# A change to a kernel

A Trainium2 kernel in Tile. Each change is traced through the code before it is run; then its result is given, and at the end why.

## The inputs

From the reference program:

~~~python
kernel_name = 'mk_seq_preln_d2_jaxref_r8_4417a1'
~~~

The reference program's inputs, by name, type and shape:

~~~text
L0_attn_x: float32 [2, 1024, 128]
L0_attn_ln1_g: float32 [2, 128]
L0_attn_ln1_b: float32 [2, 128]
L0_attn_ln2_g: float32 [2, 128]
L0_attn_ln2_b: float32 [2, 128]
L0_attn_wq: float32 [2, 128, 128]
L0_attn_bq: float32 [2, 128]
L0_attn_wk: float32 [2, 128, 128]
L0_attn_bk: float32 [2, 128]
L0_attn_wv: float32 [2, 128, 128]
L0_attn_bv: float32 [2, 128]
L0_attn_wo: float32 [2, 128, 128]
L0_attn_w1: float32 [2, 128, 512]
L0_attn_b1: float32 [2, 512]
L0_attn_w2: float32 [2, 512, 128]
L0_ffn_wqkv: float32 [2, 128, 1536]
L0_ffn_q_scale: float32 [2, 64]
L0_ffn_k_scale: float32 [2, 64]
L0_ffn_wo: float32 [2, 512, 128]
L0_ffn_ln_g: float32 [2, 128]
L0_ffn_ln_b: float32 [2, 128]
L0_ffn_w1: float32 [2, 128, 682]
L0_ffn_b1: float32 [2, 682]
L0_ffn_w2: float32 [2, 341, 128]
L0_ffn_b2: float32 [2, 128]
L1_attn_qkv_w: float32 [128, 384]
L1_attn_qkv_b: float32 [384]
L1_attn_rq_w: float32 [128, 32]
L1_attn_rq_b: float32 [32]
L1_attn_rkv_w: float32 [128, 64]
L1_attn_rkv_b: float32 [64]
L1_attn_rout_w: float32 [32, 128]
L1_attn_rout_b: float32 [128]
L1_attn_out_w: float32 [128, 128]
L1_attn_out_b: float32 [128]
L1_attn_gl_w: float32 [8, 1]
L1_attn_gr_w: float32 [8, 1]
L1_ffn_Wr: float32 [128, 64]
L1_ffn_br: float32 [64]
L1_ffn_Wup: float32 [64, 128, 32]
L1_ffn_bup: float32 [64, 32]
L1_ffn_Wgate: float32 [64, 128, 32]
L1_ffn_bgate: float32 [64, 32]
L1_ffn_Wdown: float32 [64, 32, 128]
L1_ffn_bdown: float32 [64, 128]
~~~

## The kernel

This version passes the check below. Parts that the changes do not touch are left out, as marked.

~~~python
import math
from contextlib import ExitStack
import numpy as np
import concourse.bass as bass
import concourse.tile as tile
from concourse import mybir
from concourse._compat import with_exitstack
from concourse.masks import make_identity
F32 = mybir.dt.float32
BF16 = mybir.dt.bfloat16
AF = mybir.ActivationFunctionType
ALU = mybir.AluOpType
AX = mybir.AxisListType
P = 128
D = 128
S = 1024
NB = 2
MT = S // P
NT = NB * MT
NL = 2
# ... lines 21 to 23 left out
_COLS = {}
_ROWS = {}
def _lay(table, entries):
    at = 0
# ... lines 28 to 31 left out
NCOL = _lay(
# ... lines 33 to 40 left out
NROW = _lay(
# ... lines 42 to 49 left out
_SM = {}
# ... lines 51 to 54 left out
class K:
    def col(self, name, i=0, n=P):
        at, _ = _COLS[name]
        return self.cols[:n, at + i : at + i + 1]
    def row(self, name, i=0, n=None):
        at, size = _ROWS[name]
        return self.rows[:, at + i : at + i + (n or size)]
    def sm(self, name, i=0, n=1):
        at, _ = _SM[name]
        return self.small_c[:, at + i : at + i + n]
    def big(self):
        return self.ps_big.tile([P, 1024], F32, tag="big", name=self.name("big"))
    def tr(self):
        return self.ps_tr.tile([P, 512], F32, tag="tr", name=self.name("tr"))
    def mm(self):
        return self.ps_mm.tile([P, 512], F32, tag="mm", name=self.name("mm"))
    def name(self, base):
        self.n += 1
        return f"{base}{self.n}"
def layer_norm(k, pool, src, dst, n):
    nc = k.nc
    st = pool.tile([P, n, 6], F32, tag="ln_st", name=k.name("ln_st"))
    mv = pool.tile([P, n, 2], F32, tag="ln_mv", name=k.name("ln_mv"))
    rs = pool.tile([P, n], F32, tag="ln_rs", name=k.name("ln_rs"))
    for i in range(n):
        nc.vector.bn_stats(st[:, i, :], src[:, i, :])
        nc.vector.bn_aggr(mv[:, i, :], st[:, i, :])
    nc.scalar.activation(rs, mv[:, :, 1], AF.Sqrt, bias=k.eps)
    nc.vector.reciprocal(rs, rs)
    for i in range(n):
        nc.vector.tensor_scalar(
            dst[:, i, :], src[:, i, :], mv[:, i, 0:1], rs[:, i : i + 1], ALU.subtract, ALU.mult
        )
def to_features(k, src, dst, n, g=None, b=None):
    nc = k.nc
    for j in range(0, n, 4):
        ps = k.tr()
        for i in range(4):
            nc.tensor.transpose(ps[:, i * P : (i + 1) * P], src[:, j + i, :], k.ident)
        cut = dst[:, j * P : (j + 4) * P]
        if g is None:
            nc.scalar.copy(cut, ps)
        else:
            nc.scalar.activation(cut, ps, AF.Identity, bias=b, scale=g)
# ... lines 99 to 113 left out
def norm_tiles(k, pool, src, dst, n):
    nc = k.nc
    st = pool.tile([P, n, 6], F32, tag="ln_st", name=k.name("ln_st"))
    mv = pool.tile([P, n, 2], F32, tag="ln_mv", name=k.name("ln_mv"))
    rs = pool.tile([P, n], F32, tag="ln_rs", name=k.name("ln_rs"))
    for i in range(n):
        nc.vector.bn_stats(st[:, i, :], src[:, i, :])
        nc.vector.bn_aggr(mv[:, i, :], st[:, i, :])
    nc.gpsimd.tensor_scalar(rs, mv[:, :, 1], 1e-5, None, ALU.add)
    nc.gpsimd.tensor_tensor(rs, rs, k.mhalf[:, :n], ALU.pow)
    mn = pool.tile([P, n], F32, tag="ln_mn", name=k.name("ln_mn"))
    nc.gpsimd.tensor_scalar(mn, mv[:, :, 0], -1.0, None, ALU.mult)
    for i in range(n):
        nc.gpsimd.tensor_scalar(
            dst[:, i, :], src[:, i, :], mn[:, i : i + 1], rs[:, i : i + 1], ALU.add, ALU.mult
        )
# ... lines 130 to 137 left out
class BlockA:
    def __init__(self, k, es):
        nc = k.nc
        self.k = k
        self.p1 = es.enter_context(k.tc.tile_pool(name="a1", bufs=1))
        self.p2 = es.enter_context(k.tc.tile_pool(name="a2", bufs=2))
        self.p3 = es.enter_context(k.tc.tile_pool(name="a3", bufs=3))
        p1 = self.p1
        self.b1s = p1.tile([P, 8], F32, name="b1s")
        at = _COLS["a_b1"][0]
        nc.vector.tensor_scalar(self.b1s, k.cols[:, at : at + 8], 0.851, None, ALU.mult)
        self.bks = p1.tile([P, 2], F32, name="bks")
        at = _COLS["a_bk"][0]
        nc.vector.tensor_scalar(self.bks, k.cols[:, at : at + 2], 0.125, None, ALU.mult)
        self.last = lambda: None
        self.q, self.kk, self.v = [], [], []
        for b in range(NB):
            self.q.append(p1.tile([P, S], F32, name=f"q{b}"))
            self.kk.append(p1.tile([P, S], F32, name=f"kk{b}"))
            self.v.append(p1.tile([P, MT, D], F32, name=f"v{b}"))
    def x(self, b):
        return self.k.xi[:, b * MT : (b + 1) * MT]
    def features(self, b, g, bias):
        k = self.k
        x = self.x(b)
        xn = self.p2.tile([P, MT, D], F32, tag="xn", name=k.name("xn"))
        hT = self.p2.tile([P, S], F32, tag="hT", name=k.name("hT"))
        def half(j):
# ... lines 166 to 169 left out
    def prep(self, l, b):
        k, nc = self.k, self.k.nc
        hT, steps = self.features(b, k.col("a_g1", l), k.col("a_b1n", l))
        q, kk, v = self.q[b], self.kk[b], self.v[b]
        bv = k.row("a_bv", l * D, D)[:, None, :].to_broadcast([P, 4, D])
        def keys(j):
            cut = slice(j * 512, (j + 1) * 512)
# ... lines 177 to 181 left out
        def queries(j):
            cut = slice(j * 512, (j + 1) * 512)
# ... lines 184 to 202 left out
    def core(self, l, b, st):
        k, nc = self.k, self.k.nc
        q, kk, v = self.q[b], self.kk[b], self.v[b]
        def score(qt):
            s = k.ps_a.tile([P, 2, S], F32, tag="s", name=k.name("s"))
            for j in range(2):
                for h in range(2):
                    rows = slice(h * 64, (h + 1) * 64)
                    cut = slice(j * 512, (j + 1) * 512)
# ... lines 212 to 226 left out
        def value(qt):
# ... lines 228 to 244 left out
            cut = slice(qt % 4 * P, qt % 4 * P + P)
# ... lines 246 to 251 left out
        def project(g):
# ... lines 253 to 256 left out
            for t in range(4):
                for h in range(2):
                    rows = slice(h * 64, (h + 1) * 64)
# ... lines 260 to 263 left out
            rs = self.p3.tile([P, 2, 4], F32, tag="rs", name=k.name("rs"))
# ... lines 265 to 279 left out
    def mlp(self, l, b):
# ... lines 281 to 283 left out
        hid = self.p1.tile([P, 4, S], F32, tag="hid", name=k.name("hid"))
        def up(c, j):
            i = l * 4 + c
            cut = slice(j * 512, (j + 1) * 512)
            ps = k.mm()
            nc.tensor.matmul(
                ps, k.a_w1[:, l, c * P : (c + 1) * P], hT[:, cut], start=True, stop=True
            )
            sg = self.p2.tile([P, 512], F32, tag="sg", name=k.name("sg"))
            k.table_user = nc.scalar.activation(
                sg, ps, AF.Tanh, bias=self.b1s[:, i : i + 1], scale=0.851
            ).ins
            nc.gpsimd.tensor_scalar(sg, sg, 0.5, 0.5, ALU.mult, ALU.add)
            nc.vector.scalar_tensor_tensor(
                hid[:, c, cut], ps, k.col("a_b1", i), sg, ALU.add, ALU.mult
            )
        def down(j):
            ps = k.tr()
            for i in range(4):
                m = j * 4 + i
                for c in range(4):
                    nc.tensor.matmul(
                        ps[:, i * D : (i + 1) * D], hid[:, c, m * P : (m + 1) * P],
                        k.a_w2[:, l, c, :], start=(c == 0), stop=(c == 3),
                    )
            add_tiles(k, x[:, j * 4 : j * 4 + 4], ps)
# ... lines 310 to 316 left out
def stage_a(k, later):
    nc = k.nc
    with ExitStack() as es:
# ... lines 320 to 324 left out
        units = [(l, b, {}) for l in range(NL) for b in range(NB)]
        first(0)
        l, b, st = units[0]
# ... lines 328 to 331 left out
        for i, (l, b, st) in enumerate(units):
# ... lines 333 to 338 left out
        for b in range(NB):
            cut = slice(b * MT, (b + 1) * MT)
# ... lines 341 to 355 left out
class BlockB:
    def __init__(self, k, es):
        nc = k.nc
        self.k = k
        self.p1 = es.enter_context(k.tc.tile_pool(name="b1", bufs=1))
        self.p2 = es.enter_context(k.tc.tile_pool(name="b2", bufs=2))
        self.p3 = es.enter_context(k.tc.tile_pool(name="b3", bufs=3))
        self.since, self.last = [k.table_user], None
        self.v = [[self.p1.tile([P, 8, 65], F32, name=f"v{b}{i}") for i in range(3)] for b in range(NB)]
        self.vs = [[self.p1.tile([P, 8, 65], F32, name=f"vs{b}{i}") for i in range(2)] for b in range(NB)]
        for b in range(NB):
            for t in self.v[b]:
                nc.gpsimd.memset(t[:, :, 64:], 1.0)
        self.tabs = {}
        self.preload()
# ... lines 371 to 378 left out
    def exp_ln(self, out, src, func, scale=1.0):
# ... lines 380 to 384 left out
    def tables(self, l):
# ... lines 386 to 389 left out
        for i, n in enumerate(("b_qks", "b_qksr")):
            dst = self.p2.tile([P, MT, 2, 64], F32, tag=f"tab{i}", name=k.name("tab"))
            for j in range(2):
                sc = k.row(n, (l * 2 + j) * 64, 64)[:, None, :].to_broadcast([P, MT, 64])
# ... lines 394 to 397 left out
    def prep(self, l, b, j, st):
# ... lines 399 to 405 left out
        ps = k.tr()
        for i in range(4):
            nc.tensor.transpose(ps[:, i * P : (i + 1) * P], self.x(b)[:, j * 4 + i, :], k.ident)
        for e in range(2):
            rows = slice(e * 64, e * 64 + 64)
            nc.scalar.copy(st["hT"][rows, j * 512 + e : j * 512 + e + 512], ps[rows])
    def project(self, l, b, m, st):
# ... lines 413 to 416 left out
        for j in range(2):
            cut = slice(j * 512, (j + 1) * 512)
# ... lines 419 to 454 left out
        flat = raw.rearrange("p h d -> p (h d)")
        nc.gpsimd.tensor_tensor(flat, flat, t2.rearrange("p j h d -> p (j h d)"), ALU.add)
        st["flat", m] = flat
    def score(self, l, b, m, st):
        k, nc = self.k, self.k.nc
        flat = st.pop(("flat", m))
        qT = self.p2.tile([P, 4, P], F32, tag="qT", name=k.name("qT"))
        kT = self.p2.tile([P, 4, 192], F32, tag=f"kT{b}", name=k.name("kT"))
# ... lines 463 to 465 left out
            nc.gpsimd.tensor_copy(kT[:, :, :64], st["kT"][:, :, 128:])
        for j in range(2):
            ps = k.tr()
            for c in range(4):
                at = j * 512 + c * P
# ... lines 471 to 478 left out
        for c in range(4):
            for w in range(2):
                for e in range(2):
                    rows = slice(e * 64, (e + 1) * 64)
# ... lines 483 to 487 left out
        nc.vector.tensor_reduce(nm, s4, AX.X, ALU.max, negate=True)
# ... lines 489 to 493 left out
        flat = pr.rearrange("p h t -> p (h t)")
# ... lines 495 to 521 left out
        ps = k.tr()
# ... lines 523 to 526 left out
        ps = k.mm()
# ... lines 528 to 533 left out
    def mlp(self, l, b, j, st):
# ... lines 535 to 537 left out
        ps = k.tr()[:, :256].rearrange("p (i d) -> p i d", d=64)
# ... lines 539 to 549 left out
        nc.scalar.copy(xs[:, :, 64:], ps)
        norm_tiles(k, self.p3, xs, xs, 4)
        h2 = self.p2.tile([P, 512], F32, tag="h2", name=k.name("h2"))
        to_features(k, xs, h2, 4, k.col("b_g", l), k.col("b_b", l))
        b2 = k.row("b_b2", l * D, D)[:, None, :].to_broadcast([P, 4, D])
        nc.gpsimd.tensor_tensor(x[:, t], x[:, t], b2, ALU.add)
        hid = self.p1.tile([P, 3, 512], F32, tag="hid", name=k.name("hid"))
        gelus = []
        for c, (c0, cw) in enumerate(CH):
            ag = (k.mm(), k.tr())
# ... lines 560 to 565 left out
            ins = nc.scalar.activation(
                gl[:cw], ag[1][:cw], AF.Gelu, bias=k.col("b_b1g", l * 3 + c, cw)
            ).ins
            self.after(ins, [self.last] + self.since)
            gelus.append(ins)
            nc.vector.scalar_tensor_tensor(
                hid[:cw, c, :], ag[0][:cw], k.col("b_b1a", l * 3 + c, cw), gl[:cw], ALU.add, ALU.mult
# ... lines 573 to 575 left out
        ps = k.mm()
        for i in range(4):
            for c, (c0, cw) in enumerate(CH):
                nc.tensor.matmul(
                    ps[:, i * D : (i + 1) * D], hid[:cw, c, i * P : (i + 1) * P], k.b_w2[:cw, l, c, :],
# ... lines 581 to 583 left out
    def ticks(self, b):
        k, nc = self.k, self.k.nc
        sts = [{}, {}]
        n = NL * MT
        out = []
        for g in range(n + 4):
            def tick(g=g):
                for at, group in ((g - 2, self.mix), (g - 1, self.score), (g, self.project)):
                    if 0 <= at < n:
                        group(at // MT, b, at % MT, sts[at // MT])
                at = g - 3
                if at >= 0 and at % 4 == 3:
                    l, j = at // MT, at % MT // 4
# ... lines 597 to 599 left out
                    else:
                        cut = slice(b * MT + j * 4, b * MT + j * 4 + 4)
                        nc.gpsimd.tensor_tensor(k.xo[:, cut], k.xo[:, cut], k.xi[:, cut], ALU.add)
            out.append(tick)
        return [lambda j=j: self.prep(0, b, j, sts[0]) for j in range(2)], out
def stage_b(k):
    with ExitStack() as es:
        bl = BlockB(k, es)
        (p0, t0), (p1, t1) = bl.ticks(0), bl.ticks(1)
        for f in p0 + p1:
            f()
        lag = 2
        for i in range(len(t0) + lag):
            if i < len(t0):
                t0[i]()
            if i >= lag:
                t1[i - lag]()
def load_c(k, w, I):
    nc = k.nc
    k.c_qkv = w.tile([P, 384], F32, name="c_qkv")
    k.c_rq = w.tile([P, 32], F32, name="c_rq")
    k.c_rkv = w.tile([P, 64], F32, name="c_rkv")
    k.c_rout = w.tile([32, D], F32, name="c_rout")
    k.c_out = w.tile([P, D], F32, name="c_out")
    nc.sync.dma_start(k.c_qkv, I["L1_attn_qkv_w"])
    nc.sync.dma_start(k.c_rq, I["L1_attn_rq_w"])
# ... lines 626 to 634 stand in the diff
            if i < len(t0):
# ... lines 636 to 645 stand in the diff
        self.p6 = es.enter_context(k.tc.tile_pool(name="c6", bufs=5))
    def steps(self, b):
        st = {}
        out = [lambda j=j: self.prep(b, j, st) for j in range(2)]
        out.append(lambda: self.latent_keys(b, st))
        last = None
        for m in range(MT):
            for slot in range(4):
                def both(m=m, slot=slot, last=last):
                    if last:
                        self.turn(b, *last, st)
                    self.score(b, m, slot, st)
                out.append(both)
                last = (m, slot)
            def end(m=m, last=last):
                self.turn(b, *last, st)
                self.values(b, m, st)
            out.append(end)
            last = None
            if m % 2:
# ... lines 666 to 671 stand in the diff
        t = slice(b * MT + j * 4, b * MT + j * 4 + 4)
# ... lines 673 to 679 stand in the diff
            st["local"], st["remote"] = new([P, MT, D], "local"), new([P, MT, D], "remote")
        x = k.xo[:, t]
        xn = self.p2.tile([P, 4, D], F32, tag="xn", name=k.name("xn"))
        norm_tiles(k, self.p3, x, xn, 4)
        nc.gpsimd.tensor_tensor(x, x, k.row("c_out")[:, None, :].to_broadcast([P, 4, D]), ALU.add)
        xT = st["xT"]
        to_features(k, xn, xT[:, cut], 4)
        for dst, wt, n, bias in (
            (st["qT"], k.c_qkv[:, :D], P, k.col("c_bq")),
            (st["kT"], k.c_qkv[:, D : 2 * D], P, k.col("c_bk")),
            (st["rqT"], k.c_rq, 32, k.col("c_rq", 0, 32)),
        ):
            ps = k.mm()
            nc.tensor.matmul(ps[:n], wt, xT[:, cut], start=True, stop=True)
            nc.scalar.activation(dst[:, cut], ps[:n], AF.Identity, bias=bias)
        ps = k.mm()
        for i in range(4):
            m = j * 4 + i
            nc.tensor.matmul(
                ps[:, i * D : (i + 1) * D], xT[:, m * P : (m + 1) * P], k.c_qkv[:, 2 * D :],
                start=True, stop=True,
            )
        for i in range(4):
            nc.vector.tensor_tensor(
                st["v"][:, j * 4 + i, :144].rearrange("p (h d) -> p h d", d=9)[:, :, :8],
                ps[:, i * D : (i + 1) * D].rearrange("p (h d) -> p h d", d=8),
                k.row("c_bv").rearrange("p (h d) -> p h d", d=8), ALU.add,
            )
    def latent_keys(self, b, st):
        k, nc = self.k, self.k.nc
        pooled = self.p2.tile([P, 2, 64], F32, tag="pooled", name=k.name("pooled"))
        nc.vector.tensor_reduce(
            pooled[:, 0, :], st["xT"].rearrange("p (c t) -> p c t", t=16), AX.X, ALU.add
# ... lines 713 to 715 left out
        ps = k.mm()
        nc.tensor.matmul(ps[:32, :64], k.c_rkv[:, :32], pooled[:, 0, :], start=True, stop=True)
        rk = self.p2.tile([32, 64], F32, tag="rk", name=k.name("rk"))
        nc.scalar.activation(rk, ps[:32, :64], AF.Identity, bias=k.col("c_rk", 0, 32))
        rkd = self.p2.tile([32, 4, 64], F32, tag="rkd", name=k.name("rkd"))
        for h in range(4):
            nc.vector.tensor_scalar(rkd[:, h, :], rk, k.sm("hm4", h)[:32], None, ALU.mult)
        ps = k.mm()
# ... lines 724 to 729 left out
        rb = k.row("c_rv").rearrange("p (c e d) -> p c e d", c=2, e=2)
        for e in range(2):
            rows = slice(e * 64, (e + 1) * 64)
            nc.vector.memset(rvd[rows, :, e, 8:], 1.0)
            nc.vector.tensor_tensor(
                rvd[rows, :, e, :8], rv[rows, :, e, :], rb[rows, :, e, :], ALU.add
            )
        st["rkd"], st["rvd"] = rkd, rvd
    def score(self, b, m, slot, st):
        k, nc = self.k, self.k.nc
        half, ip = slot // 2, slot % 2
        w = P if m == 0 else 2 * P
        lo = max(m - 1, 0)
        if slot == 0:
            qm = self.p2.tile([P, 4, P], F32, tag="qm", name=k.name("qm"))
            nc.gpsimd.tensor_tensor(
                qm, st["qT"][:, None, m * P : (m + 1) * P].to_broadcast([P, 4, P]),
                k.sm("hm4", 0, 4)[:, :, None].to_broadcast([P, 4, P]), ALU.mult,
            )
            st["qm"] = qm
        s = k.big().rearrange("p (g i t) -> p g i t", g=2, t=256)
# ... lines 751 to 753 left out
        for i in range(2):
            for g in range(2):
                rows = slice((2 * half + g) * 32, (2 * half + g) * 32 + 32)
                nc.tensor.matmul(
                    s[:, g, i, :w], st["qm"][rows, 2 * ip + i, :],
                    st["kT"][rows, lo * P : lo * P + w], start=False, stop=(i == 1),
# ... lines 760 to 762 left out
        nc.vector.tensor_reduce(nm, s, AX.X, ALU.max, negate=True)
        pr = self.p3.tile([P, 4, 256], F32, tag="pr", name=k.name("pr"))
        nc.vector.tensor_tensor(
            pr[:, :, :w], s, nm[:, :, None].to_broadcast([P, 4, w]), ALU.add
# ... lines 767 to 769 left out
    def turn(self, b, m, slot, st):
        k, nc = self.k, self.k.nc
        pr = st.pop(("pr", slot))
        nk = 1 if m == 0 else 2
        pT = self.p6.tile([P, 2, 4, P], F32, tag="pT", name=k.name("pT"))
        for t in range(nk):
            ps = k.tr()
            for c in range(4):
                nc.tensor.transpose(
                    ps[:, c * P : (c + 1) * P], pr[:, c, t * P : (t + 1) * P], k.ident
                )
            nc.scalar.copy(pT[:, t].rearrange("p c q -> p (c q)"), ps)
        st["pT", slot] = pT
    def values(self, b, m, st):
# ... lines 784 to 786 left out
        o = k.mm()
# ... lines 788 to 798 left out
        nc.scalar.copy(oT, o)
        ps = k.tr()
        for slot in range(4):
            cut = slice(slot * P, (slot + 1) * P)
            nc.tensor.transpose(ps[:, cut], oT[:, cut], k.ident)
        t3 = ps.rearrange("p (h r) -> p h r", r=32)
        sums = self.p3.tile([P, 16], F32, tag="sums", name=k.name("sums"))
        nc.vector.reciprocal(sums, t3[:, :, 8])
        if m == 0:
            nc.vector.tensor_scalar(sums, sums, k.sm("r1"), None, ALU.mult)
        nc.vector.tensor_tensor(
            st["local"][:, m, :].rearrange("p (h d) -> p h d", d=8), t3[:, :, :8],
            sums[:, :, None].to_broadcast([P, 16, 8]), ALU.mult,
        )
    def latent(self, b, m, st):
        k, nc = self.k, self.k.nc
        s = k.mm()
        for u in range(2):
            cut = s[:, u * 256 : (u + 1) * 256]
            nc.tensor.matmul(cut, k.identb, k.mask_l[:, m + u, :], start=True, stop=False)
            nc.tensor.matmul(
                cut, st["rqT"][:, (m + u) * P : (m + u + 1) * P],
# ... lines 821 to 824 left out
        nc.vector.tensor_reduce(nm, s, AX.X, ALU.max, negate=True)
        pr = self.p2.tile([P, 8, 64], F32, tag="prl", name=k.name("prl"))
        nc.vector.tensor_tensor(pr, s, nm[:, :, None].to_broadcast([P, 8, 64]), ALU.add)
        flat = pr.rearrange("p h t -> p (h t)")
        nc.scalar.activation(flat, flat, AF.Exp, scale=self.SCALE)
        ps = k.tr()
        for c in range(4):
            nc.tensor.transpose(ps[:, c * P : (c + 1) * P], flat[:, c * P : (c + 1) * P], k.ident)
        pT = self.p2.tile([P, 512], F32, tag="pTl", name=k.name("pTl"))
        nc.scalar.copy(pT, ps)
        o = k.mm()
# ... lines 836 to 842 left out
        nc.vector.reciprocal(sums, o[:, :, 8])
        if m == 0:
            nc.vector.tensor_scalar(sums[:, :4], sums[:, :4], k.sm("r16"), None, ALU.mult)
        lat = self.p2.tile([P, 64], F32, tag="lat", name=k.name("lat"))
        nc.vector.tensor_tensor(
            lat.rearrange("p (h d) -> p h d", d=8), o[:, :, :8],
            sums[:, :, None].to_broadcast([P, 8, 8]), ALU.mult,
        )
        lt = k.tr()
        for u in range(2):
            nc.tensor.transpose(lt[:32, u * P : (u + 1) * P], lat[:, u * 32 : u * 32 + 32], k.ident)
        latT = self.p2.tile([32, 256], F32, tag="latT", name=k.name("latT"))
        nc.scalar.copy(latT, lt[:32, :256])
        ps = k.mm()
        for u in range(2):
            nc.tensor.matmul(
                ps[:, u * D : (u + 1) * D], latT[:, u * P : (u + 1) * P], k.c_rout,
                start=True, stop=True,
            )
        nc.vector.tensor_tensor(
            st["remote"][:, m : m + 2, :], ps[:, :256].rearrange("p (i d) -> p i d", d=D),
            k.row("c_rout")[:, None, :].to_broadcast([P, 2, D]), ALU.add,
        )
    def gate(self, b, j, st):
        k, nc = self.k, self.k.nc
        t = slice(j * 4, j * 4 + 4)
# ... lines 869 to 875 stand in the diff
            )
            nc.vector.tensor_reduce(gs[:, i, :], pw, AX.X, ALU.add)
        g = gs[:, 0, :]
        nc.vector.tensor_tensor(g, g, gs[:, 1, :], ALU.add)
        nc.scalar.activation(g, g, AF.Tanh, scale=0.5)
        nc.gpsimd.tensor_scalar(g, g, 0.5, 0.5, ALU.mult, ALU.add)
        nc.gpsimd.tensor_tensor(local, local, remote, ALU.subtract)
        l3 = local.rearrange("p m (h d) -> p (m h) d", d=8)
        nc.gpsimd.tensor_tensor(l3, l3, g[:, :, None].to_broadcast([P, 64, 8]), ALU.mult)
        nc.gpsimd.tensor_tensor(local, local, remote, ALU.add)
        mT = self.p2.tile([P, 512], F32, tag="mT", name=k.name("mT"))
        to_features(k, local, mT, 4)
        ps = k.mm()
        for i in range(4):
            nc.tensor.matmul(
                ps[:, i * D : (i + 1) * D], mT[:, i * P : (i + 1) * P], k.c_out, start=True, stop=True
            )
        add_tiles(k, k.xo[:, b * MT + j * 4 : b * MT + j * 4 + 4], ps)
def load_d(k, w, I):
    nc = k.nc
    k.d_wr = w.tile([P, 64], F32, name="d_wr")
    k.d_up = w.tile([P, 2048], F32, name="d_up")
    k.d_gate = w.tile([P, 2048], F32, name="d_gate")
    k.d_down = w.tile([P, 16, D], F32, name="d_down")
    k.d_bdown = w.tile([P, 2, D], F32, name="d_bdown")
    nc.scalar.dma_start(k.d_wr, I["L1_ffn_Wr"])
    nc.scalar.dma_start(k.d_up, I["L1_ffn_Wup"])
    nc.scalar.dma_start(k.d_gate, I["L1_ffn_Wgate"])
    nc.scalar.dma_start(k.d_down, I["L1_ffn_Wdown"].rearrange("(c p) o -> p c o", p=P))
    nc.gpsimd.memset(k.d_bdown, 0.0)
    for h in range(2):
        nc.scalar.dma_start(k.d_bdown[h * 64 : (h + 1) * 64, h, :], I["L1_ffn_bdown"])
    k.d_sel = w.tile([P, 8, P], F32, name="d_sel")
    nc.scalar.dma_start(k.d_sel.rearrange("p c r -> p (c r)"), I["c_sel"])
# ... lines 910 to 1048 stand in the diff
    za, zb = zb, za
    j = 512
    while j >= 64:
        sort_pass(k, za, zb, 1024, j, False)
        za, zb = zb, za
        j //= 2
    nc.vector.tensor_scalar(zb, za, k.sm("sgn"), None, ALU.mult)
    z3 = zb.rearrange("p (c t) -> p c t", t=64)
    gs = new([P, 16], "gs")
    gm = new([P, 16], "gm")
    nc.vector.tensor_reduce(gs, z3, AX.X, ALU.add)
    every = new([P, 2048], "every")
    for j in range(4):
        ps = k.tr()
        for i in range(4):
            c = j * 4 + i
            nc.tensor.transpose(ps[:, i * P : (i + 1) * P], gs[:, c : c + 1].to_broadcast([P, P]), k.ident)
        nc.scalar.copy(every[:, j * 512 : (j + 1) * 512], ps)
    nc.vector.tensor_reduce(gm, z3, AX.X, ALU.min)
    junk = zab.rearrange("p a t -> p (a t)")
    n = new([P, 1], "n")
    above = new([P, 1], "above")
    piv = new([P, 1], "piv")
    pick = new([P, 16], "pick")
    step = 8
    nc.vector.memset(n, 8.0)
    for step in (8, 4, 2, 1, 0):
        nc.vector.scalar_tensor_tensor(
            pick, k.sm("lrank", 0, 16), n, gs, ALU.is_equal, ALU.mult, accum_out=piv
        )
        nc.vector.tensor_scalar(junk, every, piv, None, ALU.is_gt, ALU.add, accum_out=above)
        if step:
            nxt = step // 2 if step > 1 else 1
            nc.vector.tensor_scalar(above, above, 511.5, float(step), ALU.is_gt, ALU.mult)
            nc.vector.scalar_tensor_tensor(n, n, float(nxt), above, ALU.add, ALU.subtract)
        else:
            nc.vector.tensor_scalar(above, above, 511.5, None, ALU.is_gt)
            nc.vector.tensor_tensor(n, n, above, ALU.subtract)
    low = new([P, 1], "low")
    nc.vector.scalar_tensor_tensor(
        pick, k.sm("lrank", 0, 16), n, gs, ALU.is_equal, ALU.mult, accum_out=piv
# ... lines 1090 to 1092 left out
    ps = k.tr()
    nc.tensor.transpose(ps[:, :P], piv.to_broadcast([P, P]), k.ident)
    nc.vector.tensor_reduce(low, ps[:, :P], AX.X, ALU.min)
    gt = new([P, 16], "gt")
    eq = new([P, 16], "eq")
    cnt = new([P, 2], "cnt")
    one = new([P, 16], "one")
    nc.vector.memset(one, 1.0)
    nc.vector.tensor_scalar(gt, gs, low, None, ALU.is_gt, ALU.add, accum_out=cnt[:, 0:1])
    nc.vector.tensor_scalar(eq, gs, low, None, ALU.is_equal, ALU.add, accum_out=cnt[:, 1:2])
    ps = k.mm()
# ... lines 1104 to 1106 left out
    cs = new([P, 34], "cs")
    nc.vector.tensor_copy(cs, ps[:, :34])
    inc = new([P, 16], "inc")
    nc.vector.tensor_tensor_scan(inc, one, cs[:, 18:34], 0.0, ALU.mult, ALU.add)
    nc.vector.scalar_tensor_tensor(inc, inc, k.sm("sgn"), cs[:, 2:18], ALU.mult, ALU.add)
    nc.vector.scalar_tensor_tensor(inc, cs[:, 18:34], k.sm("h0n"), inc, ALU.mult, ALU.add)
    tot = new([P, 2], "tot")
    nc.vector.tensor_scalar(tot[:, 0:1], cs[:, 1:2], k.sm("h1"), None, ALU.mult)
    nc.vector.tensor_scalar(inc, inc, tot[:, 0:1], None, ALU.add)
    nc.vector.tensor_scalar(tot[:, 1:2], cs[:, 0:1], -1.0, 512.0, ALU.mult, ALU.add)
    nc.vector.scalar_tensor_tensor(eq, inc, tot[:, 1:2], eq, ALU.is_le, ALU.mult)
    nc.vector.scalar_tensor_tensor(gt, gt, 1.0, eq, ALU.mult, ALU.add, accum_out=cnt[:, 0:1])
    ps = k.mm()
    nc.tensor.matmul(ps[:, :1], k.mat["pair"], cnt[:, 0:1], start=True, stop=True)
    num = new([P, 1], "num")
    nc.vector.tensor_copy(num, ps[:, :1])
    thr = new([P, 1], "thr")
    nc.vector.scalar_tensor_tensor(
        eq, k.sm("rank", 0, 16), num, gm, ALU.is_equal, ALU.mult, accum_out=thr
    )
    ps = k.tr()
    nc.tensor.transpose(ps[:, :P], thr.to_broadcast([P, P]), k.ident)
    none = new([P, 1], "none")
    nc.vector.tensor_scalar(none, num, 0.0, 9.0, ALU.is_equal, ALU.mult)
    v = new([P, 1], "v")
    both = new([P, P], "both")
# ... lines 1133 to 1136 left out
    gtt, eqt, cum = zab[:, 0, :], zab[:, 1, :], every[:, :S]
    ones_s = every[:, S:]
    nc.vector.tensor_scalar(gtt, sT, v, None, ALU.is_gt, ALU.add, accum_out=cnt[:, 0:1])
    nc.vector.tensor_scalar(eqt, sT, v, None, ALU.is_equal, ALU.add, accum_out=cnt[:, 1:2])
    ps = k.mm()
    nc.tensor.matmul(ps[:, 0:1], k.mat["pair"], cnt[:, 0:1], start=True, stop=True)
    nc.tensor.matmul(ps[:, 1:2], k.mat["prev"], cnt[:, 1:2], start=True, stop=True)
    got = new([P, 2], "got")
# ... lines 1145 to 1147 left out
    room = new([P, 1], "room")
    nc.vector.scalar_tensor_tensor(room, num, 64.0, got[:, 0:1], ALU.mult, ALU.subtract)
    nc.vector.tensor_tensor(room, room, got[:, 1:2], ALU.subtract)
    nc.vector.scalar_tensor_tensor(eqt, cum, room, eqt, ALU.is_le, ALU.mult)
    nc.vector.tensor_tensor(gtt, gtt, eqt, ALU.add)
    nc.vector.tensor_tensor(sT, sT, gtt, ALU.mult)
    return sT
def setup(k, ctx, tc, I):
    nc = tc.nc
    k.nc, k.tc, k.n = nc, tc, 0
    k.wpool = ctx.enter_context(tc.tile_pool(name="w", bufs=1))
    k.ps_tr = ctx.enter_context(tc.tile_pool(name="ps_tr", bufs=2, space=bass.MemoryType.PSUM))
# ... lines 1160 to 1166 stand in the diff
    k.cols = w.tile([P, NCOL], F32, name="cols")
    nc.scalar.dma_start(k.cols, I["cols"])
    k.rows = w.tile([P, NROW], F32, name="rows")
    nc.scalar.dma_start(k.rows, I["rows"].partition_broadcast(P))
    k.ident = w.tile([P, P], F32, name="ident")
    make_identity(nc, k.ident)
    k.identb = w.tile([P, P], BF16, name="identb")
    nc.vector.tensor_copy(k.identb, k.ident)
    k.eps = w.tile([P, 1], F32, name="eps")
    nc.gpsimd.memset(k.eps, 1e-5)
    k.mhalf = w.tile([P, 2 * MT], F32, name="mhalf")
    nc.gpsimd.memset(k.mhalf, -0.5)
def constants(k, tmp, I):
    nc = k.nc
    w = k.wpool
    k.small_c = w.tile([P, NSM], F32, name="small_c")
    nc.sync.dma_start(k.small_c, I["c_small"])
    mats = w.tile([P, len(MATS), P], F32, name="mats")
    nc.sync.dma_start(mats, I["c_mats"].rearrange("n k m -> k n m"))
# ... lines 1186 to 1193 stand in the diff
    def masks():
        at = 0
        for t, n, rep in ((k.mask_b, P, 4), (k.mask_b0, P, 4), (k.mask_c, 256, 2), (k.mask_c0, P, 2)):
            dst = t if len(t.shape) == 3 else t.rearrange("p (r n) -> p r n", n=n)
            nc.gpsimd.tensor_copy(dst, mk[:, None, at : at + n].to_broadcast([P, rep, n]))
            at += n
        src = mk[:, at : at + 512].rearrange("p (m t) -> p m t", t=64)
        dst = k.mask_l.rearrange("p m (h t) -> p m h t", t=64)
        for h in range(4):
            nc.gpsimd.tensor_copy(dst[:, :, h, :], src)
    return masks
@with_exitstack
def tile_kernel(ctx: ExitStack, tc: tile.TileContext, I, out):
    k = K()
    setup(k, ctx, tc, I)
    with tc.tile_pool(name="wb", bufs=1) as wb:
        with tc.tile_pool(name="wa", bufs=1) as wa:
# ... lines 1211 to 1216 stand in the diff
        stage_b(k)
# ... lines 1218 to 1225 stand in the diff
    rad = ((f(1.0) + np.arange(S, dtype=f))[:, None] * freqs * f(math.pi)).astype(np.float64)
    cos, sin = np.cos(rad).astype(f), np.sin(rad).astype(f)
    sinu_s, sinu_c = np.tile(cos, (1, 2)), np.tile(sin, (1, 2))
    sign = np.where(np.arange(32) % 2 == 0, f(-1.0), f(1.0))
    rot = np.ones((2, 64, S), f)
    rot[:, :32, :] = (sinu_c + sign * sinu_s).T[None]
    rot = rot.reshape(P, S)
    half = np.arange(0, 64, 2, dtype=f)
    inv = (f(1.0) / np.power(f(10000.0), half / f(64.0))).astype(f)
    t = np.arange(S, dtype=f)
    fr = (t[:, None] * inv[None, :]).astype(np.float64)
    base = (half + f(0.4 * 64)) / f(1.4 * 64)
    power = (t - f(S // 2)) / f(32.0)
    sc = np.power(base[None, :], power[:, None]).astype(f)
    cos, sin = np.cos(fr).astype(f), np.sin(fr).astype(f)
    tab = np.empty((S, 4, 64), f)
    for j, a, b in ((0, cos * sc, sin * sc), (1, cos / sc, sin / sc)):
# ... lines 1243 to 1262 left out
    tile_i = np.arange(MT)[None, :, None]
# ... lines 1264 to 1281 left out
def layout(inputs):
    f = np.float32
    g = {n: np.asarray(v) for n, v in inputs.items()}
    def col(a):
        c = np.zeros((P, a.shape[0]), f)
        c[: a.shape[1]] = a.T
        return c
# ... lines 1289 to 1298 left out
    cols = {
# ... lines 1300 to 1306 left out
        "d_bup": g["L1_ffn_bup"].reshape(16, P), "d_bgate": g["L1_ffn_bgate"].reshape(16, P),
    }
    qks = np.stack([g["L0_ffn_q_scale"], g["L0_ffn_k_scale"]], 1)
    rows = {
# ... lines 1311 to 1347 left out
~~~

## The check

Each version is built for the chip and then run in the instruction-level simulator with its race detector on. The run must end, and the outputs must be finite and agree with the reference within bounds. A version can fail by a data race, a semaphore race, a deadlock, NaN or inf, wrong values, a read of memory that it has not written, or a refusal by the build. The simulator fills memory that was never written with NaN and refuses most reads of bytes that still belong to an earlier tile. Tile gives a tile its slot at its first write; tiles of one tag take their slots in the order in which the code first writes them, while other ready work may be reordered; a deadlock over slots is found when the kernel is built.

## Change 1, to the kernel above

~~~diff
--- before.py
+++ after.py
@@ -626,9 +626,9 @@
     nc.sync.dma_start(k.c_rkv, I["L1_attn_rkv_w"])
     nc.sync.dma_start(k.c_rout, I["L1_attn_rout_w"])
     nc.sync.dma_start(k.c_out, I["L1_attn_out_w"])
-def stage_c(k):
+def stage_c(k, front):
     with ExitStack() as es:
-        bl = BlockC(k, es)
+        bl = BlockC(k, es, front)
         t0, t1 = bl.steps(0), bl.steps(1)
         lag = 14
         for i in range(len(t0) + lag):
@@ -636,10 +636,13 @@
                 t0[i]()
             if i >= lag:
                 t1[i - lag]()
+            for f in front.todo[:2]:
+                f()
+            del front.todo[:2]
 class BlockC:
     SCALE = 1.0 / math.sqrt(8.0)
-    def __init__(self, k, es):
-        self.k = k
+    def __init__(self, k, es, front):
+        self.k, self.front = k, front
         self.p1 = es.enter_context(k.tc.tile_pool(name="c1", bufs=1))
         self.p2 = es.enter_context(k.tc.tile_pool(name="c2", bufs=2))
         self.p3 = es.enter_context(k.tc.tile_pool(name="c3", bufs=3))
@@ -666,6 +669,9 @@
                 out.append(lambda m=m: self.latent(b, m - 1, st))
             if m % 4 == 3:
                 out.append(lambda m=m: self.gate(b, m // 4, st))
+                out.append(lambda m=m: self.front.tiles(b, m // 4))
+                if b == NB - 1:
+                    out.append(lambda m=m: self.front.turn(m // 4))
         return out
     def prep(self, b, j, st):
         k, nc = self.k, self.k.nc
@@ -673,7 +679,8 @@
         cut = slice(j * 512, (j + 1) * 512)
         new = lambda shape, name: self.p2.tile(shape, F32, tag=name, name=k.name(name))
         if j == 0:
-            st["xT"], st["qT"], st["kT"] = new([P, S], "xT"), new([P, S], "qT"), new([P, S], "kT")
+            st["xT"] = self.p1.tile([P, S], F32, tag="xT", name=k.name("xT"))
+            st["qT"], st["kT"] = new([P, S], "qT"), new([P, S], "kT")
             st["rqT"] = new([32, S], "rqT")
             st["v"] = new([P, MT, 168], "v")
             nc.gpsimd.memset(st["v"], 1.0)
@@ -869,7 +876,7 @@
         local, remote = st["local"][:, t], st["remote"][:, t]
         gs = self.p2.tile([P, 2, 64], F32, tag="gs", name=k.name("gs"))
         for i, (a, wn) in enumerate(((local, "c_gl"), (remote, "c_gr"))):
-            pw = self.p2.tile([P, 64, 8], F32, tag="pw", name=k.name("pw"))
+            pw = self.p1.tile([P, 64, 8], F32, tag="pw", name=k.name("pw"))
             nc.gpsimd.tensor_tensor(
                 pw, a.rearrange("p m (h d) -> p (m h) d", d=8),
                 k.row(wn)[:, None, :].to_broadcast([P, 64, 8]), ALU.mult,
@@ -910,139 +917,163 @@
     k.d_one = w.tile([P, 1], F32, name="d_one")
     nc.gpsimd.memset(k.d_one, 1.0)
 def sort_pass(k, src, dst, kk, j, flip):
+    print('SP',src.shape,src.offset if hasattr(src,'offset') else '',kk,j,flip)
     nc = k.nc
     s, d = (t.rearrange("p (b h i) -> p b h i", h=2, i=j) for t in (src, dst))
     far = s[:, :, 1, ::-1] if flip else s[:, :, 1, :]
     nc.vector.tensor_tensor(d[:, :, 0, :], s[:, :, 0, :], far, ALU.max)
     nc.vector.tensor_tensor(d[:, :, 1, :], s[:, :, 0, :], far, ALU.min)
-def stage_d(k, out):
+class Front:
+    def __init__(self, k, w):
+        self.k, self.w, self.todo = k, w, []
+        self.xT = w.tile([P, NB * S], F32, name="xTd")
+        self.sc = w.tile([P, MT, 2, 64], F32, name="sc")
+        self.sT = w.tile([P, S], F32, name="r_sT")
+        self.zab = w.tile([P, 2, S], F32, name="r_zab")
+    def tiles(self, b, j):
+        k, nc, w = self.k, self.k.nc, self.w
+        t = slice(b * MT + j * 4, b * MT + j * 4 + 4)
+        xn = w.tile([P, 4, D], F32, tag="xnd", name=k.name("xn"))
+        norm_tiles(k, w, k.xo[:, t], xn, 4)
+        cut = self.xT[:, b * S + j * 512 : b * S + (j + 1) * 512]
+        to_features(k, xn, cut, 4)
+        ps = k.mm()
+        for i in range(4):
+            nc.tensor.matmul(
+                ps[:, i * 64 : i * 64 + 64], cut[:, i * P : (i + 1) * P], k.d_wr, start=True, stop=True
+            )
+        br = k.row("d_br")[:, None, :].to_broadcast([P, 4, 64])
+        sc = self.sc[:, j * 4 : j * 4 + 4, b, :]
+        red = w.tile([P, 4], F32, tag="red", name=k.name("red"))
+        wide = red[:, :, None].to_broadcast([P, 4, 64])
+        nc.vector.tensor_tensor(sc, ps[:, :256].rearrange("p (m e) -> p m e", e=64), br, ALU.add)
+        nc.vector.tensor_reduce(red, sc, AX.X, ALU.max)
+        nc.vector.tensor_tensor(sc, sc, wide, ALU.subtract)
+        nc.scalar.activation(sc, sc, AF.Exp)
+        nc.vector.tensor_reduce(red, sc, AX.X, ALU.add)
+        nc.vector.reciprocal(red, red)
+        nc.vector.tensor_tensor(sc, sc, wide, ALU.mult)
+    def turn(self, j):
+        print('TURN',j)
+        k, nc = self.k, self.k.nc
+        ps = k.tr()
+        for i in range(4):
+            nc.tensor.transpose(
+                ps[:, i * P : (i + 1) * P], self.sc[:, j * 4 + i].rearrange("p h e -> p (h e)"), k.ident
+            )
+        cut = slice(j * 512, (j + 1) * 512)
+        nc.scalar.copy(self.sT[:, cut], ps)
+        za, zb = self.zab[:, 0, cut], self.zab[:, 1, cut]
+        nc.vector.tensor_scalar(za, ps, k.sm("sgn"), None, ALU.mult)
+        kk = 2
+        while kk <= 512:
+            d = kk // 2
+            while d >= 1:
+                self.todo.append(
+                    lambda za=za, zb=zb, kk=kk, d=d: sort_pass(k, za, zb, kk, d, d == kk // 2)
+                )
+                za, zb = zb, za
+                d //= 2
+            kk *= 2
+def stage_d(k, out, front):
     nc = k.nc
     with ExitStack() as es:
         p1 = es.enter_context(k.tc.tile_pool(name="d1", bufs=1))
         p2 = es.enter_context(k.tc.tile_pool(name="d2", bufs=2))
-        ph = es.enter_context(k.tc.tile_pool(name="dh", bufs=21))
-        xT = p1.tile([P, NB * S], F32, name="xT")
-        sc = p1.tile([P, MT, 2, 64], F32, name="sc")
-        br = k.row("d_br")[:, None, :].to_broadcast([P, MT, 64])
-        for b in range(NB):
-            xn = p2.tile([P, MT, D], F32, tag="xn", bufs=1, name=k.name("xn"))
-            layer_norm(k, p2, k.xo[:, b * MT : (b + 1) * MT], xn, MT)
-            to_features(k, xn, xT[:, b * S : (b + 1) * S], MT)
+        slots = 28
+        ph = es.enter_context(k.tc.tile_pool(name="dh", bufs=slots))
+        xT = front.xT
+        fs = route(k, p1, front)
+        hid = {}
+        def up(tp, h, c):
+            cut = slice((tp + 2 * h) * 512, (tp + 2 * h + 1) * 512)
+            hd = hid[tp, h, c] = ph.tile([P, 2, 512], F32, tag="hid", name=k.name("hid"))
+            ua = k.big()
+            for e in range(2):
+                rows = slice((c + 8 * e) * P, (c + 8 * e + 1) * P)
+                ps = ua[:, e * 512 : (e + 1) * 512]
+                nc.tensor.matmul(ps, k.d_up[:, rows], xT[:, cut], start=True, stop=True)
+                nc.scalar.activation(hd[:, e, :], ps, AF.Silu, bias=k.col("d_bup", c + 8 * e))
+        def gate(tp, h, c):
+            cut = slice((tp + 2 * h) * 512, (tp + 2 * h + 1) * 512)
+            hd = hid[tp, h, c]
+            ga = k.big()
+            for e in range(2):
+                rows = slice((c + 8 * e) * P, (c + 8 * e + 1) * P)
+                ps = ga[:, e * 512 : (e + 1) * 512]
+                nc.tensor.matmul(ps, k.d_gate[:, rows], xT[:, cut], start=True, stop=True)
+                nc.vector.scalar_tensor_tensor(
+                    hd[:, e, :], ps, k.col("d_bgate", c + 8 * e), hd[:, e, :], ALU.add, ALU.mult
+                )
+        def weigh(tp, h, c):
+            hd = hid[tp, h, c].rearrange("p e t -> p (e t)")
+            fb = k.big()
+            for e in range(2):
+                rows = slice(h * 64 + e * 32, h * 64 + e * 32 + 32)
+                nc.tensor.matmul(
+                    fb[:, e * 512 : (e + 1) * 512], k.d_sel[rows, c, :],
+                    fs[rows, tp * 512 : (tp + 1) * 512], start=True, stop=True,
+                )
+            nc.vector.tensor_tensor(hd, hd, fb, ALU.mult)
+        def down(tp, h):
+            t = tp + 2 * h
+            at = tp * 512
+            half = slice(h * 64, h * 64 + 64)
             ps = k.mm()
-            for m in range(MT):
-                at = b * S + m * P
+            for i in range(4):
+                cols = slice(i * P, (i + 1) * P)
+                for c in range(16):
+                    nc.tensor.matmul(
+                        ps[:, cols], hid[tp, h, c % 8][:, c // 8, cols], k.d_down[:, c, :],
+                        start=(c == 0), stop=False,
+                    )
                 nc.tensor.matmul(
-                    ps[:, m * 64 : m * 64 + 64], xT[:, at : at + P], k.d_wr, start=True, stop=True
+                    ps[:, cols], fs[:, at + i * P : at + (i + 1) * P], k.d_bdown[:, h, :],
+                    start=False, stop=True,
                 )
-            nc.vector.tensor_tensor(
-                sc[:, :, b, :], ps.rearrange("p (m e) -> p m e", e=64), br, ALU.add
-            )
-        fs = route(k, p1, sc)
-        for tp in range(2):
-            hid = {}
+            tot = k.tr()
+            for i in range(4):
+                nc.tensor.matmul(
+                    tot[:, i : i + 1], fs[half, at + i * P : at + (i + 1) * P], k.d_one[half, :],
+                    start=True, stop=True,
+                )
+            rs = p2.tile([P, 4], F32, tag="rs", name=k.name("rs"))
+            nc.vector.tensor_scalar(rs, tot[:, :4], 1e-6, None, ALU.add)
+            nc.vector.reciprocal(rs, rs)
+            x = k.xo[:, t * 4 : t * 4 + 4]
+            for i in range(4):
+                nc.vector.scalar_tensor_tensor(
+                    x[:, i, :], ps[:, i * P : (i + 1) * P], rs[:, i : i + 1], x[:, i, :],
+                    ALU.mult, ALU.add,
+                )
+            nc.sync.dma_start(out[t * 512 : (t + 1) * 512, :].rearrange("(i p) d -> p i d", p=P), x)
+        parts = [(tp, h) for tp in range(2) for h in range(NB)]
+        units = [(tp, h, c) for tp, h in parts for c in range(8)]
+        for u in units[:slots]:
+            up(*u)
+        for u in units[:slots]:
+            gate(*u)
+        for tp, h in parts:
             for c in range(8):
-                for h in range(2):
-                    t = tp + 2 * h
-                    cut = slice(t * 512, (t + 1) * 512)
-                    hd = ph.tile([P, 2, 512], F32, tag="hid", name=k.name("hid"))
-                    hid[h, c] = hd
-                    ua = k.big()
-                    for e in range(2):
-                        rows = slice((c + 8 * e) * P, (c + 8 * e + 1) * P)
-                        up = ua[:, e * 512 : (e + 1) * 512]
-                        nc.tensor.matmul(up, k.d_up[:, rows], xT[:, cut], start=True, stop=True)
-                        nc.scalar.activation(hd[:, e, :], up, AF.Silu, bias=k.col("d_bup", c + 8 * e))
-            for c in range(8):
-                for h in range(2):
-                    t = tp + 2 * h
-                    cut = slice(t * 512, (t + 1) * 512)
-                    hd = hid[h, c]
-                    ga = k.big()
-                    for e in range(2):
-                        rows = slice((c + 8 * e) * P, (c + 8 * e + 1) * P)
-                        g = ga[:, e * 512 : (e + 1) * 512]
-                        bias = k.col("d_bgate", c + 8 * e)
-                        nc.tensor.matmul(g, k.d_gate[:, rows], xT[:, cut], start=True, stop=True)
-                        if tp == 0 or (2 * c + e) % 3 == 0:
-                            nc.vector.scalar_tensor_tensor(
-                                hd[:, e, :], g, bias, hd[:, e, :], ALU.add, ALU.mult
-                            )
-                        else:
-                            gt = p2.tile([P, 512], F32, tag="gate", name=k.name("gate"))
-                            nc.scalar.activation(gt, g, AF.Identity, bias=bias)
-                            nc.gpsimd.tensor_tensor(hd[:, e, :], hd[:, e, :], gt, ALU.mult)
-            for c in range(8):
-                for h in range(2):
-                    hd = hid[h, c]
-                    fb = k.big()
-                    for e in range(2):
-                        rows = slice(h * 64 + e * 32, h * 64 + e * 32 + 32)
-                        nc.tensor.matmul(
-                            fb[:, e * 512 : (e + 1) * 512], k.d_sel[rows, c, :],
-                            fs[rows, tp * 512 : (tp + 1) * 512], start=True, stop=True,
-                        )
-                    nc.vector.tensor_tensor(hd.rearrange("p e t -> p (e t)"), hd.rearrange("p e t -> p (e t)"), fb, ALU.mult)
-            for h in range(2):
-                t = tp + 2 * h
-                at = tp * 512
-                half = slice(h * 64, h * 64 + 64)
-                ps = k.mm()
-                for i in range(4):
-                    cols = slice(i * P, (i + 1) * P)
-                    for c in range(16):
-                        nc.tensor.matmul(
-                            ps[:, cols], hid[h, c % 8][:, c // 8, cols], k.d_down[:, c, :],
-                            start=(c == 0), stop=False,
-                        )
-                    nc.tensor.matmul(
-                        ps[:, cols], fs[:, at + i * P : at + (i + 1) * P], k.d_bdown[:, h, :],
-                        start=False, stop=True,
-                    )
-                tot = k.tr()
-                for i in range(4):
-                    nc.tensor.matmul(
-                        tot[:, i : i + 1], fs[half, at + i * P : at + (i + 1) * P], k.d_one[half, :],
-                        start=True, stop=True,
-                    )
-                rs = p2.tile([P, 4], F32, tag="rs", name=k.name("rs"))
-                nc.vector.tensor_scalar(rs, tot[:, :4], 1e-6, None, ALU.add)
-                nc.vector.reciprocal(rs, rs)
-                x = k.xo[:, t * 4 : t * 4 + 4]
-                for i in range(4):
-                    nc.vector.scalar_tensor_tensor(
-                        x[:, i, :], ps[:, i * P : (i + 1) * P], rs[:, i : i + 1], x[:, i, :],
-                        ALU.mult, ALU.add,
-                    )
-                nc.sync.dma_start(out[t * 512 : (t + 1) * 512, :].rearrange("(i p) d -> p i d", p=P), x)
-def route(k, p1, sc):
+                weigh(tp, h, c)
+            down(tp, h)
+            if (tp, h) == parts[0]:
+                for u in units[slots:]:
+                    up(*u)
+                for u in units[slots:]:
+                    gate(*u)
+def route(k, p1, front):
     nc = k.nc
     new = lambda shape, name: p1.tile(shape, F32, name=f"r_{name}")
-    flat = sc.rearrange("p m h e -> p (m h) e")
-    red = new([P, NT], "red")
-    nc.vector.tensor_reduce(red, flat, AX.X, ALU.max)
-    nc.vector.tensor_tensor(flat, flat, red[:, :, None].to_broadcast([P, NT, 64]), ALU.subtract)
-    nc.scalar.activation(flat, flat, AF.Exp)
-    nc.vector.tensor_reduce(red, flat, AX.X, ALU.add)
-    nc.vector.reciprocal(red, red)
-    nc.vector.tensor_tensor(flat, flat, red[:, :, None].to_broadcast([P, NT, 64]), ALU.mult)
-    sT = new([P, S], "sT")
-    zab = new([P, 2, S], "zab")
-    za, zb = zab[:, 0, :], zab[:, 1, :]
-    for j in range(2):
-        ps = k.tr()
-        for i in range(4):
-            nc.tensor.transpose(ps[:, i * P : (i + 1) * P], sc[:, j * 4 + i].rearrange("p h e -> p (h e)"), k.ident)
-        cut = slice(j * 512, (j + 1) * 512)
-        nc.scalar.copy(sT[:, cut], ps)
-        nc.vector.tensor_scalar(za[:, cut], ps, k.sm("sgn"), None, ALU.mult)
-    kk = 2
-    while kk <= 1024:
-        j = kk // 2
-        while j >= 1:
-            sort_pass(k, za, zb, kk, j, j == kk // 2)
-            za, zb = zb, za
-            j //= 2
-        kk *= 2
+    sT, zab = front.sT, front.zab
+    for f in front.todo:
+        f()
+    za, zb = zab[:, 1, :], zab[:, 0, :]
+    j = 512
+    while j >= 1:
+        sort_pass(k, za, zb, 1024, j, j == 512)
+        za, zb = zb, za
+        j //= 2
     nc.sync.dma_start(zb[:64, :], za[64:, :])
     nc.scalar.dma_start(zb[64:, :], za[:64, :])
     nc.vector.scalar_tensor_tensor(zb, zb, -1.0, za, ALU.mult, ALU.max)
@@ -1160,7 +1191,6 @@
     k.ps_mm = ctx.enter_context(tc.tile_pool(name="ps_mm", bufs=2, space=bass.MemoryType.PSUM))
     w = k.wpool
     k.xo = w.tile([P, NT, D], F32, name="xo")
-    k.xi = w.tile([P, NT, D], F32, name="xi")
     xv = I["x"].rearrange("(i p) d -> p i d", p=P)
     for b in range(NB):
         nc.sync.dma_start(k.xo[:, b * MT : (b + 1) * MT], xv[:, b * MT : (b + 1) * MT])
@@ -1186,8 +1216,6 @@
     k.mat = {n: mats[:, i, :] for i, n in enumerate(MATS)}
     mk = tmp.tile([P, 1152], F32, name="mk")
     nc.sync.dma_start(mk, I["c_masks"])
-    k.mask_b = w.tile([P, 512], BF16, name="mask_b")
-    k.mask_b0 = w.tile([P, 512], BF16, name="mask_b0")
     k.mask_c = w.tile([P, 2, 256], BF16, name="mask_c")
     k.mask_c0 = w.tile([P, 2, P], BF16, name="mask_c0")
     k.mask_l = w.tile([P, MT, 256], BF16, name="mask_l")
@@ -1211,6 +1239,9 @@
             load_a(k, wa, I)
             masks = constants(k, wa, I)
             load_b(k, wb, I)
+            k.xi = wb.tile([P, NT, D], F32, name="xi")
+            k.mask_b = wb.tile([P, 512], BF16, name="mask_b")
+            k.mask_b0 = wb.tile([P, 512], BF16, name="mask_b0")
             with tc.tile_pool(name="ps_a", bufs=1, space=bass.MemoryType.PSUM) as k.ps_a:
                 stage_a(k, masks)
         k.ps_big = ctx.enter_context(tc.tile_pool(name="ps_big", bufs=2, space=bass.MemoryType.PSUM))
@@ -1218,8 +1249,9 @@
     with tc.tile_pool(name="wcd", bufs=1) as wcd:
         load_c(k, wcd, I)
         load_d(k, wcd, I)
-        stage_c(k)
-        stage_d(k, out)
+        front = Front(k, wcd)
+        stage_c(k, front)
+        stage_d(k, out, front)
 def shape_constants():
     f = np.float32
     freqs = np.power(f(2.0), np.linspace(0.0, math.log2(5.0), 16).astype(f)).astype(f)
~~~

### Trace

1. The diff, hunk by hunk.
 - `stage_c` takes `front`, runs up to two entries of `front.todo` per trip, and `BlockC` stores `front`.
 - `steps` appends `front.tiles(b, m // 4)` after each gate, and `front.turn(m // 4)` only when `b == NB - 1`.
 - `st["xT"]` moves from pool c2 (two slots) to c1 (one slot). `pw` moves the same way.
 - `sort_pass` gains a `print`.
 - `Front` is new and holds tiles `xTd`, `sc`, `r_sT` and `r_zab` in pool wcd. `tiles` does the norm, the features and the router softmax. `turn` transposes scores and queues sort passes.
 - `stage_d` has its loops reshaped, with 28 `hid` slots in place of 21. `route` starts from `front.sT` and `front.zab`.
 - `xi`, `mask_b` and `mask_b0` move from pool w to wb. `tile_kernel` creates `Front` before stage C.

2. The moved `xi`, `mask_b` and `mask_b0`. Is any name read before it exists? They are set after `load_b` and before `stage_a(k, masks)`. The `masks` closure looks up `k.mask_b` when called, which is inside stage A. The printed uses of `xi` are in blocks A and B, and `stage_b(k)` stands inside `with ... as wb`. Block C uses `k.xo`. Closed.

3. One slot for `xT`. Can batch 1 overwrite what batch 0 still needs? Batch 0 writes it in steps 0 and 1 (`to_features(k, xn, xT[:, cut], 4)`) and its last printed reader is `latent_keys`, step 2. Batch 1's first write comes in `t1[0]` at trip 14. All readers precede it in code order, so the slot wait is met by earlier work. `pw` is written, then reduced by `nc.vector.tensor_reduce(gs[:, i, :], pw, ...)`, before the next `pw`. Both close.

4. The sort queue. Are the passes and buffers the same as before? Before, kk went from 2 to 1024, giving 1+2+...+10 = 55 swaps. `turn` now queues 1+...+9 = 45 passes per half of 512 columns. These use blocks of at most 512, so they never cross the halves. 45 is odd, so the result lies in `zab[:, 1, cut]`, and `route` sets `za = zab[:, 1, :]`. Ten passes at 1024 follow and leave `za` at plane 1, as 55 did. The lambdas bind `za, zb, kk, d` as defaults, so late binding is no trouble. The leftover entries run through `for f in front.todo: f()`. The arithmetic holds, provided both calls of `turn` happen.

5. Do both calls of `turn` happen? The steps are counted from the printed code. The head has 2 `prep` and 1 `latent_keys`, which is 3. Each m adds 4 `both` and 1 `end`, so 8 × 5 = 40. Odd m adds one `latent`, 4 in all. m = 3 and m = 7 add a gate and a `tiles` each, 4 in all. That gives 51 steps for b = 0. For b = 1, `if b == NB - 1:` adds a `turn` at m = 3 and m = 7, so 53 steps.

6. The driver loop.
 - `for i in range(len(t0) + lag):` runs i = 0..64, with len(t0) = 51 and lag = 14.
 - `if i >= lag:` leads to `t1[i - lag]()`, whose index runs from 0 at i = 14 to 50 at i = 64.
 - Before the change both lists had equal length, so the bound covered all of t1. Now t1 has indices 0..52, and 51 and 52 are never called.

7. Which steps are these? The tail of t1 for m = 7 is: end at 48, latent at 49, gate at 50, `tiles(1, 1)` at 51, `turn(1)` at 52. Check by counting up: the head is 0..2. m = 0 takes 5 (3..7), m = 1 takes 6 (8..13), m = 2 takes 5 (14..18), and m = 3 takes 5 + 1 + 3 = 9 (19..27). m = 4 takes 28..32, m = 5 takes 33..38, m = 6 takes 39..43, and m = 7 takes 44..52, with `both` at 44..47. So the gate runs, and `front.tiles(1, 1)` and `front.turn(1)` do not.

8. Does another line make up for them? `route` only drains `front.todo`, and the 45 entries there come from `turn(0)`. `stage_d` calls neither `tiles` nor `turn`. Nothing else printed writes `front.sT[:, 512:]`, `front.zab[:, :, 512:]`, `sc[:, 4:8, 1, :]` or `xTd[:, 1536:2048]`.

9. First reader of those bytes. In `route`, the first pass is j = 512 with flip. `s = src.rearrange("p (b h i) -> ...")` has b = 1, and `far = s[:, :, 1, ::-1]` is `zab[:, 1, 512:1024]` reversed. `nc.vector.tensor_tensor(d[:, :, 0, :], s[:, :, 0, :], far, ALU.max)` reads it. No instruction has ever written that range of `r_zab`. In parallel, `up(1, 1, c)` for `units[24:28]` reads `xT[:, 1536:2048]`, which is unwritten as well. Pool wcd opens after wb has closed, so these bytes may also lie where earlier tiles stood. Either way it is a read of memory that the kernel has not written under this tile.

10. The remaining places, briefly.
 - Slots of `hid`: 28 `up` and 28 `gate` calls are issued for 32 units, and the last four come after `down(*parts[0])`, which ends the use of 8 slots. `weigh` for the last part comes later still. No cycle appears.
 - Operands in `tiles`: GpSimd works on `k.xo`, `xn` and small SBUF tiles through `norm_tiles`, while VectorE reads the PSUM `ps`. The Trainium skill (PSUM) bars only GpSimd from PSUM, so these are legal.
 - `d_wr` is loaded by `load_d` before `Front` is made.
 - Space: `hid` grows by 7 × 4096 bytes, while `xi`, the masks, `gate` and the old `xn` leave. `rows` and `small_c` have unprinted widths, so the total cannot be formed.
 - The `print` lines emit no instruction. `src.offset` is guarded by `hasattr`.

11. Weighing. The space total is open and could only be met earlier, as a refusal. The missing `tiles(1, 1)` and `turn(1)` are certain on every schedule, because Python never traces them. The forecast is that the run stops on a read of never-written `r_zab` or `xTd` bytes. NaN downstream is the second possibility, if the read itself is let through.

Verdict before the run: it reads memory that it has not written, or goes out of bounds (chance of passing: 3 in 100).

### Result

The version read memory that it had not written, or went out of bounds.

~~~text
RuntimeError: Attempt to read data for sbuf tensor r_zab_7555 (id: 995) accessed memory that's potentially conflicting with
  - v12_3035 (line 364, id: 387)
  - vs00_3036 (line 365, id: 388)
~~~

## Trying a fix

Steps 6 to 9 found it: the unwritten range of `r_zab_7555` still holds bytes of stage B's `v12_3035` and `vs00_3036`. A repair must let `stage_c` reach `t1[51]` and `t1[52]`. `stage_b` has lists of equal length, so its bound stands.

~~~diff
--- before.py
+++ after.py
@@ -632,5 +632,5 @@
         t0, t1 = bl.steps(0), bl.steps(1)
         lag = 14
-        for i in range(len(t0) + lag):
+        for i in range(len(t1) + lag):
             if i < len(t0):
                 t0[i]()
~~~

Trips now run to 66, so `tiles(1, 1)` and `turn(1)` are traced and every column of `xTd`, `sc`, `r_sT` and `r_zab` is written. `t0` keeps its guard. The 45 passes of `turn(1)` are queued in the last trip: two run there, and `route` runs the other 43. The build already passed its space and slot placement with the same pools. The new risk is a wrong value or race in the second half, which looks small. Chance of passing: 90 in 100.

The patched version passed the check.

The pass confirms that the two missing steps were the fault; the patched version was not run on a chip. It cures the fault, adds no extra order and gives up nothing of the change. Calling the rest of `t1` after the loop would do as well. "already passed its space and slot placement" goes too far for the slots: that build lacked the tiles first written in `tiles(1, 1)` and `turn(1)`, though these share tags that were already in use.

## Why change 1 failed

The deciding rule is the check's: most reads of bytes that still belong to an earlier tile are refused, this one among them. Before the change both lists had 49 entries, and that equal length protected the same loop line. By the code a chip would be harmed too: the router would sort leftover bytes in place of half the scores (not run).

The trace in hindsight. The forecast was right, for the real cause. Steps 5 to 7 decided it, and the recount agrees.

Step 8 is false in "the 45 entries there come from `turn(0)`". `turn(0)` is index 27 and runs on trip 41. Two passes per trip from 41 on empty its 45 by trip 63, so `route` finds `todo` empty in the failing version. Step 8's "Nothing else printed writes" is also too wide: the passes of `route` write `zab[:, :, 512:]`, and `nc.vector.tensor_tensor(sT, sT, gtt, ALU.mult)` writes `sT`, but only after unwritten bytes have been read. Step 9's first reader stands all the same. In step 10, "bars only GpSimd from PSUM" is too narrow, since the same page bars DMA as well; `tiles` issues no DMA, so its conclusion holds.

The message settles step 11's choice between `r_zab` and `xTd`, and step 9's doubt whether earlier tiles lay there. The unwritten `xTd` range of steps 8 and 9 has the same cause and is gone in the patched version. The space total of step 10 rested on unprinted widths; the build got past it.

To carry over. When a change appends steps to only one of two lists that a single lagged loop drives, recount both lengths against the loop bound and name the steps past its last index. Then look for who else writes what those steps would have written.
